# Pipeline start-up reworked: image 0's theta/phi stacks filled by compute engines instead of DMA, with the prologue, load and split orders rearranged on every engine

A Trainium2 kernel in raw Bass, reviewed for correctness before it was run.

## The reference

~~~python
import numpy as np
import jax
import jax.numpy as jnp
def _softmax(x, axis=-1):
    return jax.nn.softmax(x, axis=axis)
def _gelu(x):
    return jax.nn.gelu(x, approximate=True)
def _silu(x):
    return jax.nn.silu(x)
def _sigmoid(x):
    return jax.nn.sigmoid(x)
def _layernorm(x, axis=-1, eps=1e-05):
    m = jnp.mean(x, axis=axis, keepdims=True)
    v = jnp.var(x, axis=axis, keepdims=True)
    return (x - m) / jnp.sqrt(v + eps)
def _scatter_add(tgt, idx, src, axis=0):
    return tgt.at[idx].add(src)
def _segment_sum(src, seg, n):
    return jax.ops.segment_sum(src, seg, n)
kernel_name = 'mk_conv_seq_d1_conv_nhwc512_r2_ec8667'
def setup_inputs(seed: int=0):
    np.random.seed(seed)
    _w = jnp.asarray
    def _rec_inputs():
        import jax
        import jax.numpy as jnp
        _gk = jax.random.key(seed)
        x = -0.000125 + 0.9999 * jax.random.normal(jax.random.fold_in(_gk, 1), (16, 32, 32, 256), jnp.float32)
        return x
    x = _rec_inputs()
    def _L0_conv_setup():
        import jax, jax.numpy as jnp
        import numpy as np
        C = 256
        def _maxpool2x2(x):
            B, H, W, Cc = x.shape
            return x.reshape(B, H // 2, 2, W // 2, 2, Cc).max(axis=(2, 4))
        key = jax.random.key(seed)
        ks = jax.random.split(key, 6)
        x = jax.random.normal(ks[0], (16, 32, 32, C), dtype=jnp.float32)
        s = lambda k, i, o: jax.random.normal(k, (i, o), dtype=jnp.float32) / np.sqrt(i)
        W_theta = s(ks[1], C, C // 8)
        W_phi = s(ks[2], C, C // 8)
        W_g = s(ks[3], C, C // 2)
        W_o = s(ks[4], C // 2, C)
        gamma = jnp.float32(0.7)
        return {'x': x, 'W_theta': W_theta, 'W_phi': W_phi, 'W_g': W_g, 'W_o': W_o, 'gamma': gamma}
    _L0_conv_all = _L0_conv_setup()
    _L0_conv_in = {k: v for k, v in _L0_conv_all.items() if k in ('W_theta', 'W_phi', 'W_g', 'W_o', 'gamma')}
    del _L0_conv_all
    return {'x': x, 'L0_conv_W_theta': _L0_conv_in['W_theta'], 'L0_conv_W_phi': _L0_conv_in['W_phi'], 'L0_conv_W_g': _L0_conv_in['W_g'], 'L0_conv_W_o': _L0_conv_in['W_o'], 'L0_conv_gamma': _L0_conv_in['gamma']}
def reference(x, L0_conv_W_theta, L0_conv_W_phi, L0_conv_W_g, L0_conv_W_o, L0_conv_gamma):
    import jax
    import jax.numpy as jnp
    def _L0_conv_ref(x, W_theta, W_phi, W_g, W_o, gamma):
        import jax, jax.numpy as jnp
        import numpy as np
        C = 256
        def _maxpool2x2(x):
            B, H, W, Cc = x.shape
            return x.reshape(B, H // 2, 2, W // 2, 2, Cc).max(axis=(2, 4))
        B, H, W, Cc = x.shape
        S = H * W
        Sk = S // 4
        theta = jnp.einsum('bhwc,cd->bhwd', x, W_theta)
        phi = _maxpool2x2(jnp.einsum('bhwc,cd->bhwd', x, W_phi))
        g = _maxpool2x2(jnp.einsum('bhwc,cd->bhwd', x, W_g))
        theta = theta.reshape(B, S, Cc // 8)
        phi = phi.reshape(B, Sk, Cc // 8)
        g = g.reshape(B, Sk, Cc // 2)
        beta = jax.nn.softmax(jnp.einsum('bqd,bkd->bqk', theta, phi), axis=-1)
        tmp = jnp.einsum('bqk,bkv->bqv', beta, g).reshape(B, H, W, Cc // 2)
        o = jnp.einsum('bhwv,vc->bhwc', tmp, W_o)
        return gamma * o + x
    def _gn(v, G=32, eps=1e-05):
        B_, H_, W_, C_ = v.shape
        g = v.reshape(B_, H_, W_, G, C_ // G)
        m = jnp.mean(g, axis=(1, 2, 4), keepdims=True)
        s = jnp.var(g, axis=(1, 2, 4), keepdims=True)
        return ((g - m) / jnp.sqrt(s + eps)).reshape(v.shape)
    def _ln_c(v, eps=1e-06):
        m = jnp.mean(v, axis=-1, keepdims=True)
        s = jnp.var(v, axis=-1, keepdims=True)
        return (v - m) / jnp.sqrt(s + eps)
    def _ln_t(v, eps=1e-05):
        m = jnp.mean(v, axis=-1, keepdims=True)
        s = jnp.var(v, axis=-1, keepdims=True)
        return (v - m) / jnp.sqrt(s + eps)
    def _to_tokens(v):
        B_, H_, W_, C_ = v.shape
        return v.reshape(B_, H_ * W_, C_)
    def _from_tokens(t, like):
        return t.reshape(like.shape)
    x = _L0_conv_ref(x, L0_conv_W_theta, L0_conv_W_phi, L0_conv_W_g, L0_conv_W_o, L0_conv_gamma)
    return x
_drawn_inputs = setup_inputs
def setup_inputs(seed=0):
    import zlib
    import numpy as np
    out = dict(_drawn_inputs(seed))
    spreads = {}
    factors = {}
    for name, (base, spread) in spreads.items():
        noise = np.random.default_rng([zlib.crc32(name.encode()), seed]).standard_normal(out[name].shape)
        drawn = base * np.exp(spread * noise) if base else spread * noise
        out[name] = jnp.asarray(drawn.astype(out[name].dtype))
    for name, factor in factors.items():
        out[name] = (out[name] * factor).astype(out[name].dtype)
    return out
~~~

## The kernel before

This version passed the check below.

~~~python
import concourse.bass as bass
from concourse import mybir
from contextlib import ExitStack
B, H, W, C = 16, 32, 32, 256
P = 128
DK = C // 8
DV = C // 2
Q = H * W
NK = Q // 4
WIN = 4
TILES = Q // P
CC = C // P
KC = NK // P
HALF = Q // 2
HT = TILES // 2
THETA = 3 * DK
STACK = THETA + 2
GW = C + 2
TP = 2 * DK
PROJ = TP + DV
WARM = 8
def nonlocal_block(nc, xt, xn, w_proj, w_out, out):
    f32, f32r = mybir.dt.float32, mybir.dt.float32r
    ALU = mybir.AluOpType
    ACT = mybir.ActivationFunctionType
    AX = mybir.AxisListType
    ctx = ExitStack()
    with ctx:
        def sb(name, shape, dt=f32):
            return ctx.enter_context(nc.sbuf_tensor(name, shape, dt))
        def bank(name):
            return ctx.enter_context(nc.psum_tensor(name, [P, HALF], f32))
        def sem(name):
            return ctx.enter_context(nc.semaphore(name))
        ident = sb("ident", [P, P])
        w_sb = sb("w_sb", [P, CC, PROJ])
        w_hi, w_lo = sb("w_hi", [P, CC, DV], f32r), sb("w_lo", [P, CC, DV], f32r)
        wo_sb, w_og = sb("wo_sb", [P, C + 1]), sb("w_og", [P, C])
        wo_hi, wo_lo = sb("wo_hi", [P, C], f32r), sb("wo_lo", [P, C], f32r)
        x_t = sb("x_t", [P, 3, 2, CC, HALF])
        x_hi, x_lo = sb("x_hi", [P, 2, 2, CC, HALF], f32r), sb("x_lo", [P, 2, 2, CC, HALF], f32r)
        x_n = sb("x_n", [P, 2, 2, HT, C])
        y_sb = sb("y_sb", [P, 2, HT, C])
        theta_hi, theta_lo = sb("theta_hi", [P, HALF], f32r), sb("theta_lo", [P, HALF], f32r)
        theta = sb("theta", [P, 3, Q], f32r)
        phi = sb("phi", [P, 3, NK], f32r)
        g_max = sb("g_max", [P, NK])
        g_hi, g_lo = sb("g_hi", [P, NK], f32r), sb("g_lo", [P, NK], f32r)
        G_hi, G_lo = sb("G_hi", [P, 3, KC, GW], f32r), sb("G_lo", [P, 3, KC, GW], f32r)
        neg_parts = sb("neg_parts", [P, P])
        neg_hi, neg_lo = sb("neg_hi", [TILES, P], f32r), sb("neg_lo", [TILES, P], f32r)
        e_sb = sb("e_sb", [P, 4, HALF])
        e_hi, e_lo = sb("e_hi", [P, 2, 4, HALF], f32r), sb("e_lo", [P, 2, 4, HALF], f32r)
        r_sum = sb("r_sum", [P, TILES])
        proj = [bank("proj0"), bank("proj1")]
        score = [bank("score0"), bank("score1")]
        shift = [bank("shift0"), bank("shift1")]
        outb = [bank("out0"), bank("out1")]
        neg_bank = score[1]
        phi_max = outb[1][:, 0:P]
        LAST = B - 1
        def tp_bank(i):
            return proj[0] if i == 1 else proj[1]
        def value_bank(i, h):
            return shift[h] if i < 2 else proj[h]
        def mix_bank(i):
            return outb[0] if i < 2 else proj[0] if i == LAST else score[0]
        def out_bank(i, t):
            if i == LAST - 2:
                return (outb[0], outb[1], proj[0])[t % 3]
            if i >= LAST - 1:
                return proj[0] if i < LAST and t == 0 else (shift[1], outb[0], outb[1], shift[0])[t % 4]
            return (outb[0], outb[1], proj[0], proj[1], shift[0], outb[0], outb[1], score[1])[t]
        def shift_bank(i, n):
            if i == LAST:
                return (score[0], score[1], proj[1], score[0])[n]
            return shift[n % 2]
        w_in, wo_in, warm_ready = sem("w_in"), sem("wo_in"), sem("warm_ready")
        x0_in = sem("x0_in")
        xt_in = [[sem(f"xt_in{s}{h}") for h in range(2)] for s in range(3)]
        xn_in = [[sem(f"xn_in{s}{h}") for h in range(2)] for s in range(2)]
        neg_in = [sem(f"neg_in{s}") for s in range(3)]
        y_out = [sem(f"y_out{h}") for h in range(2)]
        fixed_ready, ident_zero, ident_ready = sem("fixed_ready"), sem("ident_zero"), sem("ident_ready")
        w_hi_ready, w_lo_ready = sem("w_hi_ready"), sem("w_lo_ready")
        wog_ready, wo_hi_ready, wo_lo_ready = sem("wog_ready"), sem("wo_hi_ready"), sem("wo_lo_ready")
        x0_hi_ready = [sem(f"x0_hi_ready{c}") for c in range(CC)]
        x0_lo_ready = sem("x0_lo_ready")
        x_hi_ready, x_lo_ready = sem("x_hi_ready"), sem("x_lo_ready")
        tp_ready, g_ready = sem("tp_ready"), sem("g_ready")
        theta_hi_ready, theta_lo_ready = sem("theta_hi_ready"), sem("theta_lo_ready")
        theta_in, phi_in = sem("theta_in"), [sem(f"phi_in{s}") for s in range(2)]
        phi_pooled, phi_hi_ready, phi_lo_ready = sem("phi_pooled"), sem("phi_hi_ready"), sem("phi_lo_ready")
        g_pooled, g_hi_ready, g_lo_ready = sem("g_pooled"), sem("g_hi_ready"), sem("g_lo_ready")
        G_ready, G_hi_ready, G_lo_ready = sem("G_ready"), sem("G_hi_ready"), sem("G_lo_ready")
        score_ready, max_ready = sem("score_ready"), sem("max_ready")
        neg_hi_ready, neg_lo_ready = sem("neg_hi_ready"), sem("neg_lo_ready")
        neg_turned = sem("neg_turned")
        shifted_ready, e_ready, e_lo_ready = sem("shifted_ready"), sem("e_ready"), sem("e_lo_ready")
        out_ready, r_ready, y_ready = sem("out_ready"), sem("r_ready"), sem("y_ready")
        block = ctx.enter_context(nc.Block())
        def loads(i):
            return 16 * (i // 2 + 1)
        def loads_t(i, h):
            return 16 * (i // 3) if i % 3 == 0 and h == 0 else 16 * (i // 3 + 1)
        def theta_loads(i):
            return 6 * 16 * (i + 1)
        def neg_loads(i):
            return 32 * (i // 3 + 1)
        def max_row(i, r):
            return theta[THETA + r:THETA + r + 1, i % 3, :].bitcast(f32).rearrange("r (t n) -> r t n", t=TILES)
        def real(i):
            return 0 <= i < B
        @block.sync
        def _(sp):
            def load_t(i, h):
                if i >= 3:
                    sp.wait_ge(tp_ready, i - 2)
                    sp.wait_ge(x_lo_ready, 2 * (i - 3) + h + 1)
                sp.dma_start(x_t[:, i % 3, h], xt[i, h]).then_inc(xt_in[i % 3][h], 16)
            def load_n(i, h):
                if i >= 2:
                    sp.wait_ge(y_ready, TILES * (i - 2) + HT * h + HT)
                sp.dma_start(x_n[:, i % 2, h], xn[i, h]).then_inc(xn_in[i % 2][h], 16)
            def theta_into_stack(i):
                sp.wait_ge(theta_hi_ready, i + 1)
                for h in range(2):
                    rows, pixels = slice(TP * h, TP * h + DK), slice(HALF * h, HALF * (h + 1))
                    for r in (0, 2 * DK):
                        sp.dma_start(theta[r:r + DK, i % 3, pixels].bitcast(f32),
                                     theta_hi[rows, :].bitcast(f32)).then_inc(theta_in, 16)
                sp.wait_ge(phi_hi_ready, 2 * i + 2)
                sp.dma_start(phi[DK:2 * DK, i % 3, :].bitcast(f32),
                             phi[0:DK, i % 3, :].bitcast(f32)).then_inc(phi_in[i % 2], 16)
                sp.wait_ge(theta_lo_ready, i + 1)
                for h in range(2):
                    rows, pixels = slice(TP * h, TP * h + DK), slice(HALF * h, HALF * (h + 1))
                    sp.dma_start(theta[DK:2 * DK, i % 3, pixels].bitcast(f32),
                                 theta_lo[rows, :].bitcast(f32)).then_inc(theta_in, 16)
            def max_into_stack(i):
                sp.wait_ge(neg_lo_ready, i + 1)
                sp.dma_start(max_row(i, 1), neg_lo[:, :].bitcast(f32)).then_inc(neg_in[i % 3], 16)
            def store(i, h):
                sp.wait_ge(y_ready, TILES * i + HT * h + HT)
                sp.dma_start(out[i, h], y_sb[:, h]).then_inc(y_out[h], 16)
            sp.dma_start(w_sb[:, :, :], w_proj).then_inc(w_in, 16)
            sp.dma_start(x_t[:, 0, 0], xt[0, 0]).then_inc(x0_in, 16)
            load_t(0, 1)
            sp.dma_start(wo_sb[:, :], w_out).then_inc(wo_in, 16)
            for h in range(2):
                load_t(1, h)
            theta_into_stack(0)
            for h in range(2):
                load_t(2, h)
            for h in range(2):
                load_n(0, h)
            theta_into_stack(1)
            for h in range(2):
                load_t(3, h)
            max_into_stack(0)
            for s in range(2, LAST):
                a, b, d = s, s - 1, s - 2
                theta_into_stack(a)
                max_into_stack(b)
                for h in range(2):
                    if a + 2 < B:
                        load_t(a + 2, h)
                store(d, 0)
                for h in range(2):
                    load_n(b, h)
                store(d, 1)
            theta_into_stack(LAST)
            max_into_stack(LAST - 1)
            for h in range(2):
                load_n(LAST - 1, h)
            store(LAST - 2, 0)
            load_n(LAST, 0)
            max_into_stack(LAST)
            store(LAST - 2, 1)
            load_n(LAST, 1)
            store(LAST - 1, 0)
            store(LAST - 1, 1)
            store(LAST, 0)
            sp.wait_ge(y_ready, TILES * LAST + 6)
            sp.dma_start(out[LAST, 1, :, 0:2, :], y_sb[:, 1, 0:2, :]).then_inc(y_out[1], 16)
            sp.wait_ge(y_ready, TILES * LAST + 8)
            sp.dma_start(out[LAST, 1, :, 3:4, :], y_sb[:, 1, 3:4, :]).then_inc(y_out[1], 16)
            sp.wait_ge(y_out[0], 16 * B)
            sp.wait_ge(y_out[1], 16 * (B + 2))
        @block.tensor
        def _(pe):
            def theta_phi(i):
                if i == 0:
                    pe.wait_ge(w_in, 16)
                    pe.wait_ge(x0_in, 16)
                    pe.wait_ge(xt_in[0][1], 16)
                else:
                    for h in range(2):
                        pe.wait_ge(xt_in[i % 3][h], loads_t(i, h))
                if i == 2:
                    pe.wait_ge(theta_lo_ready, 1)
                    pe.wait_ge(phi_pooled, 1)
                elif i > 2:
                    pe.wait_ge(y_ready, TILES * (i - 3) + 4)
                for c in range(CC):
                    for h in range(2):
                        last = nc.tensor.matmul(tp_bank(i)[TP * h:TP * (h + 1), :], w_sb[:, c, 0:TP],
                                                x_t[:, i % 3, h, c, :], start=(c == 0), stop=(c == CC - 1))
                last.then_inc(tp_ready, 1)
            def first_values():
                for n, c in ((0, 0), (1, 0), (0, 1), (1, 1), (2, 1), (2, 0)):
                    if n == 0:
                        pe.wait_ge(x0_hi_ready[c], 1)
                        pe.wait_ge(w_hi_ready, 1)
                    elif n == 1:
                        pe.wait_ge(w_lo_ready, 1)
                    else:
                        pe.wait_ge(x0_lo_ready, 2 - c)
                    w, x = ((w_hi, x_hi), (w_lo, x_hi), (w_hi, x_lo))[n]
                    last = nc.tensor.matmul(value_bank(0, 0)[:, :], w[:, c, :], x[:, 0, 0, c, :],
                                            start=(n == 0 and c == 0), stop=(n == 2 and c == 0))
                last.then_inc(g_ready, 1)
            def values(i, h):
                if i == 1:
                    pe.wait_ge(g_pooled, h + 1)
                elif i > 1:
                    pe.wait_ge(theta_lo_ready, i + h)
                    pe.wait_ge(phi_pooled, i + h)
                pe.wait_ge(x_hi_ready, 2 * i + h)
                for c in range(CC):
                    for n, w in enumerate((w_hi, w_lo)):
                        nc.tensor.matmul(value_bank(i, h)[:, :], w[:, c, :], x_hi[:, i % 2, h, c, :],
                                         start=(c == 0 and n == 0), stop=False)
                for c in range(CC):
                    if i == 0:
                        pe.wait_ge(x0_lo_ready, CC + 1 + c)
                    elif c == 0:
                        pe.wait_ge(x_lo_ready, 2 * i + h + 1)
                    last = nc.tensor.matmul(value_bank(i, h)[:, :], w_hi[:, c, :], x_lo[:, i % 2, h, c, :],
                                            start=False, stop=(c == CC - 1))
                last.then_inc(g_ready, 1)
            def scores(i, n):
                if n == 0:
                    pe.wait_ge(theta_in, theta_loads(i))
                    pe.wait_ge(phi_in[i % 2], loads(i))
                    pe.wait_ge(phi_hi_ready, 2 * i + 2)
                    pe.wait_ge(phi_lo_ready, 2 * i + 2)
                    if i == 1 or i == LAST:
                        pe.wait_ge(max_ready, 4 * (i - 1) + 3)
                    elif i > 1:
                        pe.wait_ge(G_lo_ready, i + 1)
                elif n == 1:
                    if i > 0:
                        pe.wait_ge(neg_lo_ready, i)
                    if i > 1 and i < LAST:
                        pe.wait_ge(y_ready, TILES * (i - 2) + TILES)
                else:
                    pe.wait_ge(max_ready, 4 * i + n - 1)
                for k in range(2):
                    t = 2 * n + k
                    last = nc.tensor.matmul(score[n % 2][:, NK * k:NK * (k + 1)],
                                            theta[0:THETA, i % 3, P * t:P * (t + 1)], phi[0:THETA, i % 3, :],
                                            start=(k == 0), stop=True, skip_group_check=True)
                last.then_inc(score_ready, 1)
            def turn_max(i):
                if i == 0:
                    pe.wait_ge(ident_ready, 1)
                    pe.wait_ge(fixed_ready, 4)
                pe.wait_ge(max_ready, 4 * i + 4)
                nc.tensor.transpose(neg_bank[:, 0:P], neg_parts[:, :], ident[:, :]).then_inc(neg_turned, 1)
            def mix(i):
                if i == 0:
                    pe.wait_ge(wo_lo_ready, 1)
                elif i == 1:
                    pe.wait_ge(G_lo_ready, 1)
                elif i == LAST:
                    pe.wait_ge(y_ready, TILES * (i - 1) + 1)
                else:
                    pe.wait_ge(max_ready, 4 * (i - 1) + 3)
                pe.wait_ge(g_hi_ready, i + 1)
                pe.wait_ge(g_lo_ready, i + 1)
                n = 0
                for k in range(KC):
                    cells = slice(P * k, P * (k + 1))
                    for g, w in ((g_hi, wo_hi), (g_hi, wo_lo), (g_lo, wo_hi)):
                        last = nc.tensor.matmul(mix_bank(i)[:, C * k:C * (k + 1)], g[:, cells], w[:, :],
                                                start=(n == 0), stop=(n % 3 == 2), skip_group_check=True)
                        n += 1
                last.then_inc(G_ready, 1)
            def shifted(i, n):
                h, k = divmod(n, KC)
                if n == 0:
                    pe.wait_ge(neg_in[i % 3], neg_loads(i))
                if i == LAST:
                    if n == 0:
                        pe.wait_ge(max_ready, 4 * i + 3)
                    elif n == 1:
                        pe.wait_ge(neg_lo_ready, i + 1)
                    elif n == 2:
                        pe.wait_ge(g_pooled, 2 * i + 2)
                    else:
                        pe.wait_ge(e_ready, 4 * i + 1)
                elif n >= 2:
                    pe.wait_ge(e_ready, 4 * i + n - 1)
                elif i == LAST - 1:
                    pe.wait_ge(e_ready, 4 * (i - 1) + n + 3)
                elif i > 0:
                    pe.wait_ge(e_ready, 4 * (i - 1) + n + 3)
                    if n == 0:
                        pe.wait_ge(y_ready, TILES * (i - 1) + 4 + 1)
                else:
                    pe.wait_ge(g_pooled, 2 + n + 1)
                nc.tensor.matmul(shift_bank(i, n)[:, :], phi[0:STACK, i % 3, P * k:P * (k + 1)],
                                 theta[0:STACK, i % 3, HALF * h:HALF * (h + 1)],
                                 start=True, stop=True).then_inc(shifted_ready, 1)
            def output(i, t):
                h, w = divmod(t, HT)
                if t == 0:
                    pe.wait_ge(G_lo_ready, max(i + 1, 2))
                if t == 1 and real(i + 2):
                    pe.wait_ge(phi_hi_ready, 2 * (i + 2) + 2)
                    pe.wait_ge(phi_lo_ready, 2 * (i + 2) + 2)
                if i == LAST or (i == LAST - 1 and t > 4):
                    pe.wait_ge(y_ready, TILES * i + t - 4 + 1)
                elif i == LAST - 1 and t < 3:
                    pe.wait_ge(y_ready, TILES * (i - 1) + 5 + t + 1)
                elif i == LAST - 1:
                    pe.wait_ge(e_ready, 4 * i + t)
                elif t < 2:
                    if i > 0:
                        pe.wait_ge(y_ready, TILES * (i - 1) + 6 + t + 1)
                elif i == LAST - 2 and t == 2:
                    pe.wait_ge(g_pooled, 2 * LAST + 1)
                elif i == LAST - 2:
                    pe.wait_ge(y_ready, TILES * i + t - 3 + 1)
                elif t < 4:
                    pe.wait_ge(g_pooled, 2 * (i + 2) + t - 1)
                elif t == 4:
                    pe.wait_ge(e_ready, 4 * i + 3)
                elif t < 7:
                    pe.wait_ge(y_ready, TILES * i + t - 5 + 1)
                else:
                    pe.wait_ge(neg_lo_ready, i + 2)
                cells = slice(P * w, P * (w + 1))
                n = 0
                for k in range(KC):
                    if w == 0:
                        pe.wait_ge(e_ready, 4 * i + KC * h + k + 1)
                    for e, G in ((e_hi, G_hi), (e_hi, G_lo), (e_lo, G_hi)):
                        if w == 0 and e is e_lo:
                            pe.wait_ge(e_lo_ready, 4 * i + KC * h + k + 1)
                        last = nc.tensor.matmul(out_bank(i, t)[:, 0:GW], e[:, i % 2, KC * h + k, cells], G[:, i % 3, k, :],
                                                start=(n == 0), stop=(n == 3 * KC - 1))
                        n += 1
                last.then_inc(out_ready, 1)
            def outputs(i, ts):
                for t in ts:
                    output(i, t)
            pe.wait_ge(warm_ready, 1)
            for n in range(WARM):
                nc.tensor.matmul(score[0][:, :], e_lo[:, 1, 3, 0:P], e_lo[:, 1, 3, :], start=True, stop=True)
            first_values()
            theta_phi(0)
            values(0, 1)
            theta_phi(1)
            values(1, 0)
            scores(0, 0)
            scores(0, 1)
            values(1, 1)
            scores(0, 2)
            scores(0, 3)
            turn_max(0)
            mix(0)
            scores(1, 0)
            theta_phi(2)
            shifted(0, 0)
            shifted(0, 1)
            scores(1, 1)
            mix(1)
            shifted(0, 2)
            values(2, 0)
            scores(1, 2)
            shifted(0, 3)
            values(2, 1)
            scores(1, 3)
            for s in range(2, B):
                a, b, d = s, s - 1, s - 2
                if s > 2:
                    scores(b, 0)
                    theta_phi(a)
                    shifted(d, 2)
                    values(a, 0)
                    scores(b, 1)
                    shifted(d, 3)
                    values(a, 1)
                    scores(b, 2)
                    scores(b, 3)
                if a < LAST:
                    outputs(d, (0, 1, 2))
                    turn_max(b)
                    outputs(d, (3, 4))
                    mix(a)
                    outputs(d, (5, 6))
                    shifted(b, 0)
                    shifted(b, 1)
                    output(d, 7)
            outputs(LAST - 2, (0, 1))
            turn_max(LAST - 1)
            scores(LAST, 0)
            outputs(LAST - 2, (2, 3))
            scores(LAST, 1)
            output(LAST - 2, 4)
            shifted(LAST - 1, 0)
            shifted(LAST - 1, 1)
            output(LAST - 2, 5)
            scores(LAST, 2)
            scores(LAST, 3)
            shifted(LAST - 1, 2)
            outputs(LAST - 2, (6, 7))
            shifted(LAST - 1, 3)
            turn_max(LAST)
            outputs(LAST - 1, (0, 1, 2, 3))
            shifted(LAST, 0)
            shifted(LAST, 1)
            shifted(LAST, 2)
            mix(LAST)
            output(LAST - 1, 4)
            shifted(LAST, 3)
            outputs(LAST - 1, (5, 6, 7))
            outputs(LAST, range(TILES))
        @block.scalar
        def _(act):
            def x_high(i, h):
                act.wait_ge(xt_in[i % 3][h], loads_t(i, h))
                if i >= 2:
                    act.wait_ge(g_ready, 2 * (i - 2) + h + 1)
                nc.scalar.copy(x_hi[:, i % 2, h], x_t[:, i % 3, h]).then_inc(x_hi_ready, 1)
            def first_x_high(c):
                act.wait_ge(x0_in, 16)
                nc.scalar.copy(x_hi[:, 0, 0, c, :], x_t[:, 0, 0, c, :]).then_inc(x0_hi_ready[c], 1)
            def theta_high(i):
                act.wait_ge(tp_ready, i + 1)
                if i > 0:
                    act.wait_ge(theta_in, theta_loads(i - 1))
                nc.scalar.copy(theta_hi[:, :], tp_bank(i)[:, :]).then_inc(theta_hi_ready, 1)
            def phi_high(i):
                act.wait_ge(phi_pooled, i + 1)
                for h in range(2):
                    nc.scalar.copy(phi[0:DK, i % 3, P * h:P * (h + 1)],
                                   phi_max[TP * h + DK:TP * (h + 1), :]).then_inc(phi_hi_ready, 1)
            def g_high(i):
                act.wait_ge(g_pooled, 2 * i + 2)
                if i > 0:
                    act.wait_ge(G_ready, i)
                nc.scalar.copy(g_hi[:, :], g_max[:, :]).then_inc(g_hi_ready, 1)
            def neg_high(i):
                act.wait_ge(neg_turned, i + 1)
                if i > 0:
                    act.wait_ge(neg_in[(i - 1) % 3], neg_loads(i - 1))
                nc.scalar.copy(neg_hi[:, :], neg_bank[0:TILES, 0:P]).then_inc(neg_hi_ready, 1)
                act.wait_ge(neg_hi_ready, i + 1)
                act.dma_start(max_row(i, 0), neg_hi[:, :].bitcast(f32)).then_inc(neg_in[i % 3], 16)
            def G_high(i):
                act.wait_ge(G_ready, i + 1)
                nc.scalar.copy(G_hi[:, i % 3, :, 0:C],
                               mix_bank(i)[:, :].rearrange("p (k c) -> p k c", k=KC)).then_inc(G_hi_ready, 1)
            def exps(i, n):
                h = n // KC
                act.wait_ge(shifted_ready, 4 * i + n + 1)
                if i >= 2:
                    act.wait_ge(out_ready, TILES * (i - 2) + HT * h + HT)
                nc.scalar.activation(e_hi[:, i % 2, n, :], shift_bank(i, n)[:, :], ACT.Exp)
                if i > 0:
                    act.wait_ge(e_lo_ready, 4 * (i - 1) + n + 1)
                nc.scalar.activation(e_sb[:, n, :], shift_bank(i, n)[:, :], ACT.Exp).then_inc(e_ready, 1)
            first_x_high(0)
            x_high(0, 1)
            x_high(1, 0)
            theta_high(0)
            phi_high(0)
            x_high(1, 1)
            theta_high(1)
            act.wait_ge(wog_ready, 1)
            nc.scalar.copy(wo_hi[:, :], w_og[:, :]).then_inc(wo_hi_ready, 1)
            phi_high(1)
            x_high(2, 0)
            x_high(2, 1)
            g_high(0)
            neg_high(0)
            G_high(0)
            g_high(1)
            theta_high(2)
            exps(0, 0)
            exps(0, 1)
            G_high(1)
            phi_high(2)
            exps(0, 2)
            exps(0, 3)
            for s in range(2, B):
                a, b, d = s, s - 1, s - 2
                if s > 2:
                    theta_high(a)
                    exps(d, 2)
                    phi_high(a)
                    exps(d, 3)
                if a == 2:
                    x_high(a + 1, 0)
                    g_high(a)
                    x_high(a + 1, 1)
                elif a < LAST:
                    x_high(a + 1, 0)
                    x_high(a + 1, 1)
                    g_high(a)
                neg_high(b)
                if a < LAST:
                    G_high(a)
                exps(b, 0)
                exps(b, 1)
            exps(LAST - 1, 2)
            neg_high(LAST)
            exps(LAST - 1, 3)
            g_high(LAST)
            exps(LAST, 0)
            exps(LAST, 1)
            G_high(LAST)
            exps(LAST, 2)
            exps(LAST, 3)
            act.wait_ge(y_ready, TILES * LAST + 7)
            act.dma_start(out[LAST, 1, :, 2:3, :], y_sb[:, 1, 2:3, :]).then_inc(y_out[1], 16)
        @block.gpsimd
        def _(pool):
            nc.gpsimd.memset(e_lo[:, 1, 3, :].bitcast(f32), 0.0).then_inc(warm_ready, 1)
            nc.gpsimd.memset(ident[:, :], 0.0).then_inc(ident_zero, 1)
            pool.wait_ge(ident_zero, 1)
            nc.gpsimd.affine_select(out=ident[:, :], in_=ident[:, :], compare_op=ALU.not_equal, fill=1.0,
                                    base=0, pattern=[[-1, P]], channel_multiplier=1).then_inc(ident_ready, 1)
            def x_low(i, h):
                pool.wait_ge(x_hi_ready, 2 * i + h)
                nc.gpsimd.tensor_tensor(x_lo[:, i % 2, h], x_t[:, i % 3, h], x_hi[:, i % 2, h].bitcast(f32),
                                        ALU.subtract).then_inc(x_lo_ready, 1)
            def e_low(i, n):
                pool.wait_ge(e_ready, 4 * i + n + 1)
                nc.gpsimd.tensor_tensor(e_lo[:, i % 2, n, :], e_sb[:, n, :], e_hi[:, i % 2, n, :].bitcast(f32),
                                        ALU.subtract).then_inc(e_lo_ready, 1)
            def g_low(i):
                pool.wait_ge(g_hi_ready, i + 1)
                nc.gpsimd.tensor_tensor(g_lo[:, :], g_max[:, :], g_hi[:, :].bitcast(f32),
                                        ALU.subtract).then_inc(g_lo_ready, 1)
            pool.wait_ge(wo_in, 16)
            nc.gpsimd.tensor_scalar(w_og[:, :], wo_sb[:, 0:C], wo_sb[:, C:C + 1], None, ALU.mult).then_inc(wog_ready, 1)
            pool.wait_ge(x0_lo_ready, 2 * CC)
            nc.gpsimd.sem_inc(x_lo_ready, 2)
            x_low(1, 0)
            x_low(1, 1)
            pool.wait_ge(wo_hi_ready, 1)
            nc.gpsimd.tensor_tensor(wo_lo[:, :], w_og[:, :], wo_hi[:, :].bitcast(f32),
                                    ALU.subtract).then_inc(wo_lo_ready, 1)
            g_low(0)
            x_low(2, 0)
            x_low(2, 1)
            g_low(1)
            e_low(0, 0)
            e_low(0, 1)
            for s in range(2, B):
                a, b, d = s, s - 1, s - 2
                e_low(d, 2)
                e_low(d, 3)
                if a == 2:
                    g_low(a)
                    x_low(a + 1, 0)
                    x_low(a + 1, 1)
                elif a < LAST:
                    x_low(a + 1, 0)
                    g_low(a)
                    x_low(a + 1, 1)
                e_low(b, 0)
                e_low(b, 1)
            e_low(LAST - 1, 2)
            e_low(LAST - 1, 3)
            g_low(LAST)
            for n in range(4):
                e_low(LAST, n)
        @block.vector
        def _(dve):
            v = nc.vector
            def phi_pool(i):
                dve.wait_ge(theta_hi_ready, i + 1)
                if i >= 3:
                    dve.wait_ge(y_ready, TILES * (i - 3) + TILES)
                elif i > 0:
                    dve.wait_ge(phi_hi_ready, 2 * i)
                    dve.wait_ge(phi_lo_ready, 2 * i)
                v.tensor_reduce(phi_max, tp_bank(i)[:, :].rearrange("p (w n) -> p n w", w=WIN),
                                AX.X, ALU.max).then_inc(phi_pooled, 1)
            def theta_low(i):
                v.tensor_tensor(theta_lo[:, :], tp_bank(i)[:, :], theta_hi[:, :].bitcast(f32),
                                ALU.subtract).then_inc(theta_lo_ready, 1)
            def phi_low(i):
                for h in range(2):
                    dve.wait_ge(phi_hi_ready, 2 * i + h + 1)
                    cells = slice(P * h, P * (h + 1))
                    v.tensor_tensor(phi[2 * DK:THETA, i % 3, cells], phi_max[TP * h + DK:TP * (h + 1), :],
                                    phi[0:DK, i % 3, cells].bitcast(f32), ALU.subtract).then_inc(phi_lo_ready, 1)
            def g_pool(i, h):
                dve.wait_ge(g_ready, 2 * i + h + 1)
                if i > 0:
                    dve.wait_ge(g_lo_ready, i)
                v.tensor_reduce(g_max[:, P * h:P * (h + 1)], value_bank(i, h)[:, :].rearrange("p (w n) -> p n w", w=WIN),
                                AX.X, ALU.max).then_inc(g_pooled, 1)
            def maxima(i, n):
                dve.wait_ge(score_ready, 4 * i + n + 1)
                if n == 0 and i > 0:
                    dve.wait_ge(neg_turned, i)
                v.tensor_reduce(neg_parts[:, 2 * n:2 * n + 2], score[n % 2][:, :].rearrange("p (t k) -> p t k", t=2),
                                AX.X, ALU.max, negate=True).then_inc(max_ready, 1)
            def neg_low(i):
                dve.wait_ge(neg_hi_ready, i + 1)
                if i > 0:
                    dve.wait_ge(neg_in[(i - 1) % 3], neg_loads(i - 1))
                v.tensor_tensor(neg_lo[:, :], neg_bank[0:TILES, 0:P], neg_hi[:, :].bitcast(f32),
                                ALU.subtract).then_inc(neg_lo_ready, 1)
            def G_low(i):
                dve.wait_ge(G_hi_ready, i + 1)
                v.tensor_tensor(G_lo[:, i % 3, :, 0:C], mix_bank(i)[:, :].rearrange("p (k c) -> p k c", k=KC),
                                G_hi[:, i % 3, :, 0:C].bitcast(f32), ALU.subtract).then_inc(G_lo_ready, 1)
            def reciprocal(i, t):
                dve.wait_ge(out_ready, TILES * i + t + 1)
                v.reciprocal(r_sum[:, t:t + 1], out_bank(i, t)[:, C:C + 1]).then_inc(r_ready, 1)
            def finish(i, t):
                h, w = divmod(t, HT)
                if w == 0:
                    dve.wait_ge(xn_in[i % 2][h], loads(i))
                    if i > 0:
                        dve.wait_ge(y_out[h], 16 * i)
                dve.wait_ge(r_ready, TILES * i + t + 1)
                v.scalar_tensor_tensor(y_sb[:, h, w, :], out_bank(i, t)[:, 0:C], r_sum[:, t:t + 1],
                                       x_n[:, i % 2, h, w, :], ALU.mult, ALU.add).then_inc(y_ready, 1)
            v.memset(neg_parts[:, :], 0.0).then_inc(fixed_ready, 1)
            v.memset(phi[THETA:STACK, :, :].bitcast(f32), 1.0).then_inc(fixed_ready, 1)
            v.memset(G_hi[:, :, :, C:GW].bitcast(f32), 1.0).then_inc(fixed_ready, 1)
            v.memset(G_lo[:, :, :, C:GW].bitcast(f32), 0.0).then_inc(fixed_ready, 1)
            dve.wait_ge(w_in, 16)
            v.tensor_copy(w_hi[:, :, :], w_sb[:, :, TP:PROJ]).then_inc(w_hi_ready, 1)
            dve.wait_ge(w_hi_ready, 1)
            v.tensor_tensor(w_lo[:, :, :], w_sb[:, :, TP:PROJ], w_hi[:, :, :].bitcast(f32),
                            ALU.subtract).then_inc(w_lo_ready, 1)
            dve.wait_ge(x0_in, 16)
            v.tensor_copy(x_hi[:, 0, 0, 1, :], x_t[:, 0, 0, 1, :]).then_inc(x0_hi_ready[1], 1)
            for c in (1, 0):
                dve.wait_ge(x0_hi_ready[c], 1)
                v.tensor_tensor(x_lo[:, 0, 0, c, :], x_t[:, 0, 0, c, :], x_hi[:, 0, 0, c, :].bitcast(f32),
                                ALU.subtract).then_inc(x0_lo_ready, 1)
            def finishes(i, ts):
                for t in ts:
                    reciprocal(i, t)
                    finish(i, t)
            dve.wait_ge(x_hi_ready, 1)
            for c in range(CC):
                v.tensor_tensor(x_lo[:, 0, 1, c, :], x_t[:, 0, 1, c, :], x_hi[:, 0, 1, c, :].bitcast(f32),
                                ALU.subtract).then_inc(x0_lo_ready, 1)
            g_pool(0, 0)
            phi_pool(0)
            theta_low(0)
            phi_low(0)
            g_pool(0, 1)
            phi_pool(1)
            theta_low(1)
            phi_low(1)
            maxima(0, 0)
            g_pool(1, 0)
            maxima(0, 1)
            maxima(0, 2)
            maxima(0, 3)
            g_pool(1, 1)
            neg_low(0)
            G_low(0)
            maxima(1, 0)
            phi_pool(2)
            theta_low(2)
            maxima(1, 1)
            G_low(1)
            phi_low(2)
            g_pool(2, 0)
            maxima(1, 2)
            g_pool(2, 1)
            maxima(1, 3)
            for s in range(2, B):
                a, b, d = s, s - 1, s - 2
                if s > 2:
                    maxima(b, 0)
                    phi_pool(a)
                    theta_low(a)
                    maxima(b, 1)
                    g_pool(a, 0)
                    phi_low(a)
                    maxima(b, 2)
                    if a < LAST:
                        g_pool(a, 1)
                    maxima(b, 3)
                if a < LAST:
                    finishes(d, (0,))
                    neg_low(b)
                    finishes(d, (1, 2, 3, 4, 5))
                    G_low(a)
                    finishes(d, (6, 7))
            finishes(LAST - 2, (0,))
            neg_low(LAST - 1)
            finishes(LAST - 2, (1,))
            maxima(LAST, 0)
            finishes(LAST - 2, (2,))
            maxima(LAST, 1)
            finishes(LAST - 2, (3, 4))
            maxima(LAST, 2)
            maxima(LAST, 3)
            finishes(LAST - 2, (5, 6, 7))
            neg_low(LAST)
            g_pool(LAST, 1)
            finishes(LAST - 1, (0, 1, 2, 3, 4))
            G_low(LAST)
            finishes(LAST - 1, (5, 6, 7))
            finishes(LAST, range(TILES))
_INS = ["x", "L0_conv_W_theta", "L0_conv_W_phi", "L0_conv_W_g", "L0_conv_W_o", "L0_conv_gamma"]
def kernel(**inputs):
    import numpy as _np
    import concourse.bacc as _bacc
    from concourse import mybir as _mybir
    from concourse.bass_utils import run_bass_kernel_spmd as _run
    nc = _bacc.Bacc("TRN2", target_bir_lowering=False, num_devices=1)
    x, w_t, w_p, w_g, w_o, gamma = (_np.asarray(inputs[name]) for name in _INS)
    cells = x.reshape(B, 2, 8, 2, 16, 2, C)
    laid = {
        "in_xt": cells.transpose(0, 1, 6, 3, 5, 4, 2).reshape(B, 2, CC, P, HALF).transpose(0, 1, 3, 2, 4),
        "in_xn": cells.transpose(0, 1, 4, 2, 3, 5, 6).reshape(B, 2, P, HT, C),
        "in_w_proj": _np.concatenate([w_t, w_p, w_g], axis=1).reshape(CC, P, PROJ).transpose(1, 0, 2),
        "in_w_out": _np.concatenate([w_o, _np.broadcast_to(_np.reshape(gamma, (1, 1)), (P, 1))], axis=1),
    }
    arrays, args = {}, []
    for name, a in laid.items():
        arrays[name] = _np.ascontiguousarray(a)
        args.append(nc.dram_tensor(name, a.shape, _mybir.dt.from_np(a.dtype), kind="ExternalInput").ap())
    out = nc.dram_tensor("out", (B, 2, P, HT, C), _mybir.dt.float32, kind="ExternalOutput").ap()
    nonlocal_block(nc, *args, out)
    r = _run(nc, [arrays], core_ids=[0])
    y = r.results[0]["out"].reshape(B, 2, 16, 8, 2, 2, C).transpose(0, 1, 3, 4, 2, 5, 6)
    return y.reshape(B, H, W, C)
~~~

## The change

The change shortens the time before the first scores can run. For image 0 the high, low and repeated rows of `theta` and `phi` are written straight into the stacks by ScalarE, VectorE and GpSimd, so no DMA round trip through `theta_hi` and `theta_lo` is needed. The counts of `theta_hi_ready`, `theta_lo_ready`, `theta_in` and `phi_in` now start at image 1. The prologue order on all engines is rearranged around this, and the loads of `x_t` and the first half of each x split are issued earlier in the steady loop.

~~~diff
--- before.py
+++ after.py
@@ -89,8 +89,10 @@
         x_hi_ready, x_lo_ready = sem("x_hi_ready"), sem("x_lo_ready")
         tp_ready, g_ready = sem("tp_ready"), sem("g_ready")
         theta_hi_ready, theta_lo_ready = sem("theta_hi_ready"), sem("theta_lo_ready")
         theta_in, phi_in = sem("theta_in"), [sem(f"phi_in{s}") for s in range(2)]
+        theta0_hi_ready, theta0_lo_ready = sem("theta0_hi_ready"), sem("theta0_lo_ready")
+        theta0_copied, phi0_copied = [sem(f"theta0_copied{h}") for h in range(2)], sem("phi0_copied")
         phi_pooled, phi_hi_ready, phi_lo_ready = sem("phi_pooled"), sem("phi_hi_ready"), sem("phi_lo_ready")
         g_pooled, g_hi_ready, g_lo_ready = sem("g_pooled"), sem("g_hi_ready"), sem("g_lo_ready")
         G_ready, G_hi_ready, G_lo_ready = sem("G_ready"), sem("G_hi_ready"), sem("G_lo_ready")
         score_ready, max_ready = sem("score_ready"), sem("max_ready")
@@ -102,10 +104,12 @@
         def loads(i):
             return 16 * (i // 2 + 1)
         def loads_t(i, h):
             return 16 * (i // 3) if i % 3 == 0 and h == 0 else 16 * (i // 3 + 1)
+        def phi_loads(i):
+            return 16 * ((i + 1) // 2)
         def theta_loads(i):
-            return 6 * 16 * (i + 1)
+            return 6 * 16 * i
         def neg_loads(i):
             return 32 * (i // 3 + 1)
         def max_row(i, r):
             return theta[THETA + r:THETA + r + 1, i % 3, :].bitcast(f32).rearrange("r (t n) -> r t n", t=TILES)
@@ -122,18 +126,18 @@
                 if i >= 2:
                     sp.wait_ge(y_ready, TILES * (i - 2) + HT * h + HT)
                 sp.dma_start(x_n[:, i % 2, h], xn[i, h]).then_inc(xn_in[i % 2][h], 16)
             def theta_into_stack(i):
-                sp.wait_ge(theta_hi_ready, i + 1)
+                sp.wait_ge(theta_hi_ready, i)
                 for h in range(2):
                     rows, pixels = slice(TP * h, TP * h + DK), slice(HALF * h, HALF * (h + 1))
                     for r in (0, 2 * DK):
                         sp.dma_start(theta[r:r + DK, i % 3, pixels].bitcast(f32),
                                      theta_hi[rows, :].bitcast(f32)).then_inc(theta_in, 16)
                 sp.wait_ge(phi_hi_ready, 2 * i + 2)
                 sp.dma_start(phi[DK:2 * DK, i % 3, :].bitcast(f32),
                              phi[0:DK, i % 3, :].bitcast(f32)).then_inc(phi_in[i % 2], 16)
-                sp.wait_ge(theta_lo_ready, i + 1)
+                sp.wait_ge(theta_lo_ready, i)
                 for h in range(2):
                     rows, pixels = slice(TP * h, TP * h + DK), slice(HALF * h, HALF * (h + 1))
                     sp.dma_start(theta[DK:2 * DK, i % 3, pixels].bitcast(f32),
                                  theta_lo[rows, :].bitcast(f32)).then_inc(theta_in, 16)
@@ -146,26 +150,24 @@
             sp.dma_start(w_sb[:, :, :], w_proj).then_inc(w_in, 16)
             sp.dma_start(x_t[:, 0, 0], xt[0, 0]).then_inc(x0_in, 16)
             load_t(0, 1)
             sp.dma_start(wo_sb[:, :], w_out).then_inc(wo_in, 16)
-            for h in range(2):
-                load_t(1, h)
-            theta_into_stack(0)
-            for h in range(2):
-                load_t(2, h)
+            for i in (1, 2):
+                for h in range(2):
+                    load_t(i, h)
             for h in range(2):
                 load_n(0, h)
             theta_into_stack(1)
+            max_into_stack(0)
             for h in range(2):
                 load_t(3, h)
-            max_into_stack(0)
             for s in range(2, LAST):
                 a, b, d = s, s - 1, s - 2
+                for h in range(2):
+                    if a + 2 < B:
+                        load_t(a + 2, h)
                 theta_into_stack(a)
                 max_into_stack(b)
-                for h in range(2):
-                    if a + 2 < B:
-                        load_t(a + 2, h)
                 store(d, 0)
                 for h in range(2):
                     load_n(b, h)
                 store(d, 1)
@@ -197,9 +199,9 @@
                 else:
                     for h in range(2):
                         pe.wait_ge(xt_in[i % 3][h], loads_t(i, h))
                 if i == 2:
-                    pe.wait_ge(theta_lo_ready, 1)
+                    pe.wait_ge(theta0_lo_ready, 2)
                     pe.wait_ge(phi_pooled, 1)
                 elif i > 2:
                     pe.wait_ge(y_ready, TILES * (i - 3) + 4)
                 for c in range(CC):
@@ -223,9 +225,9 @@
             def values(i, h):
                 if i == 1:
                     pe.wait_ge(g_pooled, h + 1)
                 elif i > 1:
-                    pe.wait_ge(theta_lo_ready, i + h)
+                    pe.wait_ge(theta_lo_ready, i + h - 1)
                     pe.wait_ge(phi_pooled, i + h)
                 pe.wait_ge(x_hi_ready, 2 * i + h)
                 for c in range(CC):
                     for n, w in enumerate((w_hi, w_lo)):
@@ -239,11 +241,17 @@
                     last = nc.tensor.matmul(value_bank(i, h)[:, :], w_hi[:, c, :], x_lo[:, i % 2, h, c, :],
                                             start=False, stop=(c == CC - 1))
                 last.then_inc(g_ready, 1)
             def scores(i, n):
+                if i == 0 and n in (0, 2):
+                    pe.wait_ge(theta0_copied[n // 2], 1)
+                    pe.wait_ge(theta0_lo_ready, n // 2 + 1)
                 if n == 0:
-                    pe.wait_ge(theta_in, theta_loads(i))
-                    pe.wait_ge(phi_in[i % 2], loads(i))
+                    if i == 0:
+                        pe.wait_ge(phi0_copied, 1)
+                    else:
+                        pe.wait_ge(theta_in, theta_loads(i))
+                        pe.wait_ge(phi_in[i % 2], phi_loads(i))
                     pe.wait_ge(phi_hi_ready, 2 * i + 2)
                     pe.wait_ge(phi_lo_ready, 2 * i + 2)
                     if i == 1 or i == LAST:
                         pe.wait_ge(max_ready, 4 * (i - 1) + 3)
@@ -362,24 +370,24 @@
             first_values()
             theta_phi(0)
             values(0, 1)
             theta_phi(1)
-            values(1, 0)
             scores(0, 0)
             scores(0, 1)
-            values(1, 1)
+            values(1, 0)
             scores(0, 2)
             scores(0, 3)
+            theta_phi(2)
             turn_max(0)
+            values(1, 1)
             mix(0)
             scores(1, 0)
-            theta_phi(2)
             shifted(0, 0)
             shifted(0, 1)
             scores(1, 1)
             mix(1)
+            values(2, 0)
             shifted(0, 2)
-            values(2, 0)
             scores(1, 2)
             shifted(0, 3)
             values(2, 1)
             scores(1, 3)
@@ -439,11 +447,22 @@
                 act.wait_ge(x0_in, 16)
                 nc.scalar.copy(x_hi[:, 0, 0, c, :], x_t[:, 0, 0, c, :]).then_inc(x0_hi_ready[c], 1)
             def theta_high(i):
                 act.wait_ge(tp_ready, i + 1)
-                if i > 0:
+                if i > 1:
                     act.wait_ge(theta_in, theta_loads(i - 1))
                 nc.scalar.copy(theta_hi[:, :], tp_bank(i)[:, :]).then_inc(theta_hi_ready, 1)
+            def first_theta_high():
+                act.wait_ge(tp_ready, 1)
+                for h in range(2):
+                    nc.scalar.copy(theta[0:DK, 0, HALF * h:HALF * (h + 1)],
+                                   tp_bank(0)[TP * h:TP * h + DK, :]).then_inc(theta0_hi_ready, 1)
+            def first_copies():
+                act.wait_ge(phi_hi_ready, 2)
+                nc.scalar.copy(phi[DK:2 * DK, 0, :], phi[0:DK, 0, :].bitcast(f32)).then_inc(phi0_copied, 1)
+                act.wait_ge(theta0_hi_ready, 2)
+                nc.scalar.copy(theta[2 * DK:THETA, 0, HALF:Q],
+                               theta[0:DK, 0, HALF:Q].bitcast(f32)).then_inc(theta0_copied[1], 1)
             def phi_high(i):
                 act.wait_ge(phi_pooled, i + 1)
                 for h in range(2):
                     nc.scalar.copy(phi[0:DK, i % 3, P * h:P * (h + 1)],
@@ -474,42 +493,40 @@
                     act.wait_ge(e_lo_ready, 4 * (i - 1) + n + 1)
                 nc.scalar.activation(e_sb[:, n, :], shift_bank(i, n)[:, :], ACT.Exp).then_inc(e_ready, 1)
             first_x_high(0)
             x_high(0, 1)
+            first_theta_high()
             x_high(1, 0)
-            theta_high(0)
             phi_high(0)
+            first_copies()
             x_high(1, 1)
             theta_high(1)
             act.wait_ge(wog_ready, 1)
             nc.scalar.copy(wo_hi[:, :], w_og[:, :]).then_inc(wo_hi_ready, 1)
             phi_high(1)
             x_high(2, 0)
+            neg_high(0)
+            g_high(0)
+            theta_high(2)
             x_high(2, 1)
-            g_high(0)
-            neg_high(0)
             G_high(0)
             g_high(1)
-            theta_high(2)
             exps(0, 0)
             exps(0, 1)
+            phi_high(2)
             G_high(1)
-            phi_high(2)
             exps(0, 2)
             exps(0, 3)
             for s in range(2, B):
                 a, b, d = s, s - 1, s - 2
+                if a < LAST:
+                    x_high(a + 1, 0)
                 if s > 2:
                     theta_high(a)
                     exps(d, 2)
                     phi_high(a)
                     exps(d, 3)
-                if a == 2:
-                    x_high(a + 1, 0)
-                    g_high(a)
-                    x_high(a + 1, 1)
-                elif a < LAST:
-                    x_high(a + 1, 0)
+                if a < LAST:
                     x_high(a + 1, 1)
                     g_high(a)
                 neg_high(b)
                 if a < LAST:
@@ -549,29 +566,32 @@
             pool.wait_ge(wo_in, 16)
             nc.gpsimd.tensor_scalar(w_og[:, :], wo_sb[:, 0:C], wo_sb[:, C:C + 1], None, ALU.mult).then_inc(wog_ready, 1)
             pool.wait_ge(x0_lo_ready, 2 * CC)
             nc.gpsimd.sem_inc(x_lo_ready, 2)
+            pool.wait_ge(theta0_hi_ready, 1)
+            pool.wait_ge(wog_ready, 1)
+            nc.gpsimd.tensor_copy(theta[2 * DK:THETA, 0, 0:HALF],
+                                  theta[0:DK, 0, 0:HALF].bitcast(f32)).then_inc(theta0_copied[0], 1)
+            pool.wait_ge(theta0_copied[0], 1)
             x_low(1, 0)
             x_low(1, 1)
             pool.wait_ge(wo_hi_ready, 1)
             nc.gpsimd.tensor_tensor(wo_lo[:, :], w_og[:, :], wo_hi[:, :].bitcast(f32),
                                     ALU.subtract).then_inc(wo_lo_ready, 1)
-            g_low(0)
             x_low(2, 0)
             x_low(2, 1)
             g_low(1)
             e_low(0, 0)
             e_low(0, 1)
             for s in range(2, B):
                 a, b, d = s, s - 1, s - 2
+                if s > 2 and a < LAST:
+                    x_low(a + 1, 0)
                 e_low(d, 2)
                 e_low(d, 3)
-                if a == 2:
-                    g_low(a)
+                if s == 2:
                     x_low(a + 1, 0)
-                    x_low(a + 1, 1)
-                elif a < LAST:
-                    x_low(a + 1, 0)
+                if a < LAST:
                     g_low(a)
                     x_low(a + 1, 1)
                 e_low(b, 0)
                 e_low(b, 1)
@@ -583,9 +603,9 @@
         @block.vector
         def _(dve):
             v = nc.vector
             def phi_pool(i):
-                dve.wait_ge(theta_hi_ready, i + 1)
+                dve.wait_ge(theta_hi_ready, i)
                 if i >= 3:
                     dve.wait_ge(y_ready, TILES * (i - 3) + TILES)
                 elif i > 0:
                     dve.wait_ge(phi_hi_ready, 2 * i)
@@ -594,8 +614,24 @@
                                 AX.X, ALU.max).then_inc(phi_pooled, 1)
             def theta_low(i):
                 v.tensor_tensor(theta_lo[:, :], tp_bank(i)[:, :], theta_hi[:, :].bitcast(f32),
                                 ALU.subtract).then_inc(theta_lo_ready, 1)
+            def first_phi_pool():
+                dve.wait_ge(tp_ready, 1)
+                for h in range(2):
+                    rows = slice(TP * h + DK, TP * (h + 1))
+                    last = v.tensor_reduce(phi_max[rows, :], tp_bank(0)[rows, :].rearrange("p (w n) -> p n w", w=WIN),
+                                           AX.X, ALU.max)
+                last.then_inc(phi_pooled, 1)
+            def first_theta_low():
+                for h in range(2):
+                    pixels = slice(HALF * h, HALF * (h + 1))
+                    dve.wait_ge(theta0_hi_ready, h + 1)
+                    v.tensor_tensor(theta[DK:2 * DK, 0, pixels], tp_bank(0)[TP * h:TP * h + DK, :],
+                                    theta[0:DK, 0, pixels].bitcast(f32), ALU.subtract).then_inc(theta0_lo_ready, 1)
+            def first_g_low():
+                dve.wait_ge(g_hi_ready, 1)
+                v.tensor_tensor(g_lo[:, :], g_max[:, :], g_hi[:, :].bitcast(f32), ALU.subtract).then_inc(g_lo_ready, 1)
             def phi_low(i):
                 for h in range(2):
                     dve.wait_ge(phi_hi_ready, 2 * i + h + 1)
                     cells = slice(P * h, P * (h + 1))
@@ -657,30 +693,31 @@
             dve.wait_ge(x_hi_ready, 1)
             for c in range(CC):
                 v.tensor_tensor(x_lo[:, 0, 1, c, :], x_t[:, 0, 1, c, :], x_hi[:, 0, 1, c, :].bitcast(f32),
                                 ALU.subtract).then_inc(x0_lo_ready, 1)
+            first_phi_pool()
+            first_theta_low()
+            phi_low(0)
             g_pool(0, 0)
-            phi_pool(0)
-            theta_low(0)
-            phi_low(0)
-            g_pool(0, 1)
+            maxima(0, 0)
+            maxima(0, 1)
             phi_pool(1)
-            theta_low(1)
-            phi_low(1)
-            maxima(0, 0)
-            g_pool(1, 0)
-            maxima(0, 1)
             maxima(0, 2)
             maxima(0, 3)
-            g_pool(1, 1)
+            theta_low(1)
+            g_pool(0, 1)
+            phi_low(1)
             neg_low(0)
-            G_low(0)
-            maxima(1, 0)
+            first_g_low()
             phi_pool(2)
             theta_low(2)
+            g_pool(1, 0)
+            maxima(1, 0)
+            g_pool(1, 1)
+            G_low(0)
             maxima(1, 1)
+            phi_low(2)
             G_low(1)
-            phi_low(2)
             g_pool(2, 0)
             maxima(1, 2)
             g_pool(2, 1)
             maxima(1, 3)
~~~

## The check

The check is the build for the chip, then a run in the instruction-level simulator with its race detector on. The run must end, and the outputs must be finite and agree with the reference within bounds. The ways it can end:

A. it passes
B. a data race: two accesses to the same memory (SBUF, PSUM or DRAM) that nothing orders, a PSUM bank conflict among them
C. a semaphore race: a wait that different increments can meet, or an increment or clear that is not ordered with a wait and can change what the wait sees
D. deadlock or hang: instructions wait on each other for ever, whether the build finds the cycle, the simulator stops, or the run times out
E. NaN or inf turns up in an output or on the way
F. wrong values: finite, but they differ from the reference by more than the check allows
G. a read of memory that was never written or still holds another tile's data, or an access out of bounds
H. the build refuses the kernel: no space, an operand or instruction that the hardware rules do not allow, or a check of the builder such as low-precision accumulation
I. the chip stops the program with an error

## The review, before the run

**Shifted counts.** `theta_high(i)` and `theta_low(i)` now run only for i ≥ 1, so each leaves its semaphore at i.
- `theta_into_stack` and `phi_pool` wait for i. `values(i, h)` waits for `i + h - 1`, which is `theta_low(i+h-1)` as before.
- `theta_loads(i) = 96*i` matches six DMAs per image from image 1. `theta_high(2)` waits for 96.
- `phi_loads` gives 16, 16, 32, 32 for i = 1..4 and 128 for i = 15. `phi_in[1]` receives eight increments of 16 and `phi_in[0]` seven, so both match.

**Stack of image 0.**
- `theta` rows 0:32 come from `first_theta_high` and rows 32:64 from `first_theta_low`. Rows 64:96 come from Pool for half 0 and ScalarE for half 1.
- `scores(0,0)` and `scores(0,1)` read only pixels 0:512. They wait for `theta0_copied[0]` and `theta0_lo_ready` ≥ 1, and the latter implies the high rows.
- `scores(0,2)` waits for the second pair.
- `phi` rows are covered by `phi0_copied`, `phi_hi_ready` 2 and `phi_lo_ready` 2. Nothing is read unwritten.
- Slot 0 is rewritten by `theta_into_stack(3)` only after `tp_ready` 4, which the in-order PE reaches after every `shifted(0, n)`.

**PSUM sharing.**
- After `theta_phi(0)`, ScalarE reads `proj[1]` partitions 0:32 and 64:96 while VectorE reads 32:64 and 96:128, with nothing ordering the two. By the Trainium skill's PSUM page, collisions are per bank and 32-partition quadrant, so these are disjoint.
- The passing version already overlapped `phi_high` h=1 with `phi_low` h=0 in `outb[1]` in the same way.
- `first_theta_low` enters each ScalarE quadrant only after `theta0_hi_ready` h+1.
- `theta_phi(2)` waits for `theta0_lo_ready` 2, which covers all three readers of `proj[1]`.

**Other banks in the new PE order.**
- `values(1,h)` waits for `g_pooled` h+1.
- `shifted(0,0)` and `shifted(0,1)` wait for 3 and 4.
- `scores(1,1)` waits for `neg_lo_ready` 1.
- `mix(1)` waits for `G_lo_ready` 1.
- `values(2,0)` and `values(2,1)` wait for `theta_low(1)` and `theta_low(2)`.
- The order of `g_pooled`, `g_ready` and `score_ready` increments is unchanged.

**`g_lo_ready` now has two incrementing engines.** `g_low(1)` on Pool needs `g_hi_ready` 2. That needs `G_ready` 1, hence `mix(0)`, which waits for `first_g_low`. The increments are ordered, and so are the two writes of `g_lo`.

**Deadlock, prologue.**
- Pool's wait for `theta0_hi_ready` depends only on `theta_phi(0)`, which needs nothing later from Pool.
- `turn_max(0)` needs `maxima(0,3)`, which precedes `neg_low(0)` on VectorE.
- `theta_high(2)` needs `theta_in` 96, which needs `theta_low(1)` and `phi_high(1)`; both come earlier.
- `mix(0)` needs `wo_lo`, `g_high(0)` and `first_g_low`, none of which wait on it.
- `phi_high(2)` follows two `exps` whose `shifted` calls need `g_pooled` 4, already reached.

**Deadlock, steady loop.**
- `load_t(a+2, h)` needs `tp_ready` a and the x split of image a-1, both from earlier trips.
- `x_high(a+1,0)` needs `values(a-1,0)` from the previous trip. Pool's earlier `x_low(a+1,0)` depends only on that.
- Each x split still runs once; a = 14 produces image 15.

**Same-engine hazards.** `first_copies` waits for its own `phi_hi_ready` 2 and `theta0_hi_ready` 2. `g_pool(1,0)` waits for `g_lo_ready` 1 before overwriting `g_max`. `first_phi_pool` increments on the last of two in-order VectorE reductions, as `exps` already does on ScalarE.

**Numerics and shapes.** The extra copies move values already rounded to f32r. The row order hi/lo/hi against hi/hi/lo is preserved. All starts are on 32-row boundaries.

**Least trusted place.** The Pool `tensor_copy` from partitions 0:32 to 64:96 is the kernel's first Pool instruction that changes partitions. It is fenced by `wog_ready` before and `theta0_copied[0]` after, and PE waits for it. ScalarE and VectorE already shift quadrants this way, and no rule seen forbids it on Pool.

A 88%, B 4%, C 2%, D 2%, E 0.5%, F 1%, G 0.5%, H 1.5%, I 0.5%.

Forecast: A

## The result

The version passed the check.

## An earlier try

An earlier version of this change failed with a data race:

~~~text
RaceCondition: Serialization hazard (Pool instruction with Q7 core 4 writing SBUF partitions 64-79 then Pool instruction with Q7 core 0 writing SBUF partitions 64-79): the earlier instruction is Pool instruction #9 and engine Pool is only synchronized with Pool instructions through #6 when the current instruction issues; two Q7 cores both reading, or both writing, the same 16 SBUF partitions at the same time can corrupt data and hang the Pool engine (seen on trn2 hardware). Make the Pool engine wait for the earlier instruction's completion before it issues the current one.
Earlier instruction:
I-3235 :  PL TensorScalarPtr wait:S[wo_in]>=16 out=[dt.float32@w_og_set:[[256, 128], [1, 256]]] in=[dt.float32@wo_sb_set:[[257, 128], [1, 256]], dt.float32@wo_sb_set+256:[[257, 128], [1, 1]]] op0=AluOpType.mult reverse0=False op1=AluOpType.bypass reverse1=False apply_transpose=False is_tensor_scalar_addr=False is_scalar_tensor_tensor=False is_tensor_tensor_scan=False negate_second_output=False  update:S[wog_ready]++1
Current instruction:
[cut]
~~~

From that version to this one:

~~~diff
--- before.py
+++ after.py
@@ -568,8 +568,10 @@
             pool.wait_ge(x0_lo_ready, 2 * CC)
             nc.gpsimd.sem_inc(x_lo_ready, 2)
             pool.wait_ge(theta0_hi_ready, 1)
+            pool.wait_ge(wog_ready, 1)
             nc.gpsimd.tensor_copy(theta[2 * DK:THETA, 0, 0:HALF],
                                   theta[0:DK, 0, 0:HALF].bitcast(f32)).then_inc(theta0_copied[0], 1)
+            pool.wait_ge(theta0_copied[0], 1)
             x_low(1, 0)
             x_low(1, 1)
             pool.wait_ge(wo_hi_ready, 1)
~~~

## Which parts matter

Each of these was run through the same check:

- the change without its part at lines 201 to 375 (from `pe.wait_ge(theta_lo_ready, 1)`) of the kernel before: deadlocked ("DeadlockException: Deadlock detected! / simulate(): machine quiescent with 21 timeline(s) still parked — deadlock: /   core 0 I-2585: parked on SemWait { wait: SyncWait { sync_type: semaphore, id: 144, ant_name: Some("phi_pooled"), wait_mode: sem_ge_imm, wait_value: Some(2), wait_reg: None }, receive_overhead_ns: 8 }")
- the change without its part at lines 566 to 682 (from `e_low(d, 2)`) of the kernel before: deadlocked ("DeadlockException: Deadlock detected! / simulate(): machine quiescent with 31 timeline(s) still parked — deadlock: /   core 0 I-2575: parked on SemWait { wait: SyncWait { sync_type: semaphore, id: 144, ant_name: Some("phi_pooled"), wait_mode: sem_ge_imm, wait_value: Some(1), wait_reg: None }, receive_overhead_ns: 8 }")

## Why

**The Pool copy across partitions.** This is the only place where a version is shown failing by race. The copy reads `theta[0:DK, 0, 0:HALF]`, partitions 0 to 31, and writes `theta[2 * DK:THETA, 0, 0:HALF]`, partitions 64 to 95. By the tool message, Q7 core 0 then writes partitions 64-79, which core 4 writes in an ordinary Pool instruction.

The Trainium skill's page "GPSIMD Engine Reference" says consecutive Pool instructions are no barrier between the eight cores. In the earlier try core 4 could still be writing `w_og` when core 0 started. The two write different tensors; by the message the hazard is two cores writing the same 16 partitions at the same time. The message names that `w_og` instruction as the earlier one; the later one is cut, and the copy fits it.

Two lines close it. `pool.wait_ge(wog_ready, 1)` orders the `w_og` multiply before the copy. `pool.wait_ge(theta0_copied[0], 1)` orders the copy before `x_low(1, 0)`, in which core 4 writes partitions 64 to 79 of `x_lo`. The earlier try lacked both lines and its report names only the first pair. A version lacking only the second is not run.

**PE's waits for image 0.** `theta_into_stack(0)` is gone, so `phi_in[0]` is first raised by `theta_into_stack(2)`. The new `scores` waits for `phi0_copied` and `theta0_copied` instead.

With the PE edits at lines 201 to 375 left out (the move of `values(2, 0)` before `shifted(0, 2)` stayed in), the run deadlocked, and the lines give this cycle:
- PE reaches `scores(0, 0)` after `theta_phi(1)` and `values(1, 0)`. The old `pe.wait_ge(phi_in[i % 2], loads(i))` asks for 16.
- Sync has `theta_into_stack(2)` after `theta_into_stack(1)`, which waits for `phi_hi_ready` 4, so for `phi_high(1)`.
- ScalarE is in `phi_high(1)`, waiting for `phi_pooled` 2. That is the printed wait.
- VectorE has `phi_pool(1)` after `maxima(0, 0)`, which waits for `score_ready` 1 from `scores(0, 0)`.

**VectorE's shifted counts.** `theta_high(1)` is now the first to raise `theta_hi_ready`. `first_phi_pool` therefore waits for `tp_ready` 1.

With all the VectorE edits and the Pool steady-loop edits left out, the run deadlocked on `phi_pooled` 1. On ScalarE `phi_high(0)` precedes `theta_high(1)` and waits for `phi_pooled` 1. On VectorE the old `phi_pool(0)` waits for `theta_hi_ready` 1. Each waits for the other. The Pool edits in that part do not enter this cycle.

**Counts over all trips.** `theta_loads(i) = 96*i` matches six DMAs per image from image 1. `phi_loads` gives 16, 16, 32, 32 for images 1 to 4, and 128 for image 15, which is eight increments on `phi_in[1]`. An off-by-one here would give a hang or an early read of the stack; not run.

**`proj[1]` during image 0.** ScalarE reads partitions 0:32 and 64:96 while VectorE reduces 32:64 and 96:128. These are different quadrants. `first_theta_low` enters ScalarE's quadrants only after `dve.wait_ge(theta0_hi_ready, h + 1)`. `theta_phi(2)` rewrites the bank only after `pe.wait_ge(theta0_lo_ready, 2)`, and the reduction precedes those subtractions on VectorE. A reduction over all 128 partitions, as in the general `phi_pool` but behind `tp_ready` alone, would share quadrants with the ScalarE copy, with nothing ordering the two reads; not run.

**`g_lo` with two writers.** VectorE makes the first increment of `g_lo_ready`, Pool the rest. `g_low(1)` needs `g_hi_ready` 2, whose `g_high(1)` needs `G_ready` 1 from `mix(0)`, which waits for `g_lo_ready` 1.

**Not settled.** The part runs do not isolate the steady-loop reorderings, the quadrant sharing or the `g_lo_ready` ordering. For those, the full pass and the waits in the code are the evidence.

## On a chip

The Trainium skill's page "PSUM — Partial Sum Buffer" reports that different quadrants of one bank run clean on trn2, which supports the unordered ScalarE and VectorE reads of `proj[1]`. No chip run is shown of a Pool copy whose output partitions belong to other cores. That the two fences suffice there rests on the simulator's model and on the code.

## The review in hindsight

The forecast was right. What decided it was tracing the shifted counts ("each leaves its semaphore at i") and the prologue order engine by engine. The two part runs deadlocked: one kept most of PE's old waits and order, the other VectorE's and Pool's old steady loop, while the rest moved to the new ones.

The review also put its least trust in the right spot, the Pool copy, and named both fences. Its reason, "no rule seen forbids it on Pool", is incomplete: nothing shown forbids the fenced copy, but a rule makes the fences matter. Core 0 writes partitions that core 4 writes in the neighbouring Pool instructions, and Pool program order does not separate the cores. The review named the two waits but not the Pool instructions they separate, nor why the copy without them is a race. Laying the output 64:96 against 16 partitions per core would have shown the shared partitions before any run; that writes to different tensors there count as a hazard is what the tool message adds.

## What to carry to other kernels

When a Pool instruction writes partitions other than those it reads, work out which Q7 core writes which 16 partitions. Check that every earlier Pool instruction in which another core writes those partitions has completed before it issues, and that it has completed before the next such one issues. When the first trip of a pipeline gets its own path, recount every semaphore the general path used to raise on that trip, on every engine that waits for it. Here both part runs deadlocked, one keeping most of PE's old waits and order, the other VectorE's together with Pool's old steady loop.
